# A change to a kernel

A Trainium2 kernel in raw Bass. Each change is traced through the code before it is run; then its result is given, and at the end why.

## The reference

~~~python
import numpy as np
import jax
import jax.numpy as jnp
def _softmax(x, axis=-1):
    return jax.nn.softmax(x, axis=axis)
def _gelu(x):
    return jax.nn.gelu(x, approximate=True)
def _silu(x):
    return jax.nn.silu(x)
def _sigmoid(x):
    return jax.nn.sigmoid(x)
def _layernorm(x, axis=-1, eps=1e-05):
    m = jnp.mean(x, axis=axis, keepdims=True)
    v = jnp.var(x, axis=axis, keepdims=True)
    return (x - m) / jnp.sqrt(v + eps)
def _scatter_add(tgt, idx, src, axis=0):
    return tgt.at[idx].add(src)
def _segment_sum(src, seg, n):
    return jax.ops.segment_sum(src, seg, n)
kernel_name = 'mk_rec_standalone_d1_rec_r8_7edb0b'
def setup_inputs(seed: int=0):
    np.random.seed(seed)
    _w = jnp.asarray
    def _rec_inputs():
        import jax
        import jax.numpy as jnp
        _rk = jax.random.key(seed)
        r_x = -0.000520686 + 1.00062 * jax.random.normal(jax.random.fold_in(_rk, 1), (512, 2, 1024), jnp.float32)
        return r_x
    r_x = _rec_inputs()
    def _L0_rec_setup():
        import jax, jax.numpy as jnp
        import numpy as np
        B, L, D, F = (1024, 2, 1024, 4096)
        key = jax.random.key(seed)
        k1, k2, k3 = jax.random.split(key, 3)
        scale = 1.0 / np.sqrt(D)
        x = jax.random.normal(k1, (B, L, D), dtype=jnp.float32)
        W_enc = jax.random.normal(k2, (L, D, F), dtype=jnp.float32) * scale
        b_enc = jnp.zeros((F,), dtype=jnp.float32)
        W_dec = jax.random.normal(k3, (L, F, D), dtype=jnp.float32) * scale
        b_dec = jnp.zeros((L, D), dtype=jnp.float32)
        return {'x': x, 'W_enc': W_enc, 'b_enc': b_enc, 'W_dec': W_dec, 'b_dec': b_dec}
    _L0_rec_all = _L0_rec_setup()
    _L0_rec_in = {k: v for k, v in _L0_rec_all.items() if k in ('W_enc', 'b_enc', 'W_dec', 'b_dec')}
    del _L0_rec_all
    return {'r_x': r_x, 'L0_rec_W_enc': _L0_rec_in['W_enc'], 'L0_rec_b_enc': _L0_rec_in['b_enc'], 'L0_rec_W_dec': _L0_rec_in['W_dec'], 'L0_rec_b_dec': _L0_rec_in['b_dec']}
def reference(r_x, L0_rec_W_enc, L0_rec_b_enc, L0_rec_W_dec, L0_rec_b_dec):
    import jax
    import jax.numpy as jnp
    def _L0_rec_ref(x, W_enc, b_enc, W_dec, b_dec):
        import jax, jax.numpy as jnp
        import numpy as np
        B, L, D, F = (1024, 2, 1024, 4096)
        f = jax.nn.relu(jnp.einsum('bld,ldf->bf', x, W_enc) + b_enc)
        x_hat = jnp.einsum('bf,lfd->bld', f, W_dec) + b_dec
        return x_hat
    y = _L0_rec_ref(r_x, L0_rec_W_enc, L0_rec_b_enc, L0_rec_W_dec, L0_rec_b_dec)
    return y
_drawn_inputs = setup_inputs
def setup_inputs(seed=0):
    import zlib
    import numpy as np
    out = dict(_drawn_inputs(seed))
    spreads = {'L0_rec_b_enc': (0.0, 0.1), 'L0_rec_b_dec': (0.0, 0.1)}
    factors = {}
    for name, (base, spread) in spreads.items():
        noise = np.random.default_rng([zlib.crc32(name.encode()), seed]).standard_normal(out[name].shape)
        drawn = base * np.exp(spread * noise) if base else spread * noise
        out[name] = jnp.asarray(drawn.astype(out[name].dtype))
    for name, factor in factors.items():
        out[name] = (out[name] * factor).astype(out[name].dtype)
    return out
~~~

## The kernel

This version passes the check below.

~~~python
from contextlib import ExitStack
import concourse.bass as bass
from concourse import mybir
def autoencoder_kernel(nc, xT, w_enc, b_enc, w_dec, b_dec, outT):
    F32 = mybir.dt.float32
    F32R = mybir.dt.float32r
    ACT = mybir.ActivationFunctionType
    ALU = mybir.AluOpType
    P = 128
    K, B = xT.shape
    LAYERS, F, D = w_dec.shape
    BANKS = 8
    W = BANKS * P
    ENC_K, DEC_K = K // P, F // P
    ENC_PASSES, DEC_PASSES = F // W, LAYERS * D // W
    assert D == W and B == 512
    SPLIT = 4
    RAW = 8
    AHEAD = SPLIT - 1
    assert ENC_K % RAW == 0 and DEC_K % RAW == 0 and RAW % SPLIT == 0
    PIECES = 4
    PIECE = W // PIECES
    WARM = 8
    ENC_ROUNDS, DEC_ROUNDS = ENC_K // RAW, DEC_K // RAW
    DEC_FIRST = ENC_PASSES * ENC_ROUNDS
    w_enc = w_enc.rearrange("l d f -> (l d) f")
    with ExitStack() as ctx:
        def sbuf(name, shape, dt=F32):
            return ctx.enter_context(nc.sbuf_tensor(name, shape, dt))
        def sem(name):
            return ctx.enter_context(nc.semaphore(name))
        x_sb = sbuf("x_sb", [P, ENC_K, B])
        f_sb = sbuf("f_sb", [P, DEC_K, B])
        w_raw = sbuf("w_raw", [P, RAW, W])
        w_hi = sbuf("w_hi", [P, SPLIT, W], F32R)
        w_lo = sbuf("w_lo", [P, SPLIT, W], F32R)
        v_hi = sbuf("v_hi", [P, SPLIT, B], F32R)
        v_lo = sbuf("v_lo", [P, SPLIT, B], F32R)
        out_sb = sbuf("out_sb", [P, BANKS, B])
        zeros = sbuf("zeros", [P, B], mybir.dt.bfloat16)
        b_enc_sb = sbuf("b_enc_sb", [P, DEC_K])
        b_dec_sb = sbuf("b_dec_sb", [P, DEC_PASSES * BANKS])
        sums = ctx.enter_context(nc.psum_tensor("sums", [P, BANKS, B], F32))
        w_loaded = [sem(f"w_loaded{s}") for s in range(RAW)]
        x_loaded = [sem(f"x_loaded{j}") for j in range(ENC_K)]
        bias_loaded = sem("bias_loaded")
        piece_loaded = [sem(f"piece_loaded{q}") for q in range(PIECES - 1)]
        hi_begun = sem("hi_begun")
        hi_helped = sem("hi_helped")
        lo_begun = sem("lo_begun")
        zeros_set = sem("zeros_set")
        hi_done = sem("hi_done")
        lo_done = sem("lo_done")
        tile_multiplied = sem("tile_multiplied")
        bank_drained = sem("bank_drained")
        stored = [sem(f"stored{m}") for m in range(BANKS)]
        block = ctx.enter_context(nc.Block())
        @block.sync
        def _(sp):
            def load_w(src, rounds, j):
                if type(rounds) is not int or rounds * RAW + j >= RAW:
                    sp.wait_ge(lo_done, rounds * RAW + (j - RAW + 1))
                sp.dma_start(w_raw[:, j % RAW, :], src).then_inc(w_loaded[j % RAW], 16)
            def store(h):
                for m in range(BANKS):
                    sp.wait_ge(bank_drained, (ENC_PASSES + h) * BANKS + m + 1)
                    row = (h * BANKS + m) * P
                    sp.dma_start(outT[row:row + P, :], out_sb[:, m, :]).then_inc(stored[m], 16)
            for j in range(ENC_K):
                sp.dma_start(x_sb[:, j, :], xT[j * P:(j + 1) * P, :]).then_inc(x_loaded[j], 16)
                if j > 0:
                    load_w(w_enc[j * P:(j + 1) * P, 0:W], 0, j)
                else:
                    for q in range(PIECES):
                        cols = slice(q * PIECE, (q + 1) * PIECE)
                        sp.dma_start(w_raw[:, 0, cols], w_enc[0:P, cols]).then_inc(
                            piece_loaded[q] if q < PIECES - 1 else w_loaded[0], 16)
            sp.dma_start(b_enc_sb[:], b_enc).then_inc(bias_loaded, 16)
            sp.dma_start(b_dec_sb[:], b_dec).then_inc(bias_loaded, 16)
            with sp.Fori(1, ENC_PASSES) as g:
                for j in range(ENC_K):
                    load_w(w_enc[j * P:(j + 1) * P, bass.ds(g * W, W)], g * ENC_ROUNDS, j)
            for h in range(DEC_PASSES):
                first = DEC_FIRST + h * DEC_ROUNDS
                for j in range(RAW):
                    load_w(w_dec[h, j * P:(j + 1) * P, :], first, j)
                if h > 0:
                    store(h - 1)
                with sp.Fori(1, DEC_ROUNDS) as r:
                    for j in range(RAW):
                        load_w(w_dec[h, bass.ds(r * (RAW * P) + j * P, P), :], r + first, j)
            store(DEC_PASSES - 1)
            for m in range(BANKS):
                sp.wait_ge(stored[m], DEC_PASSES * 16)
        @block.scalar
        def _(act):
            def hi(v, rounds, j):
                act.wait_ge(w_loaded[j % RAW], (rounds + (j // RAW + 1)) * 16)
                if type(rounds) is not int or rounds * RAW + j >= SPLIT:
                    act.wait_ge(tile_multiplied, rounds * (RAW * BANKS) + (j + 1 - SPLIT) * BANKS)
                nc.scalar.copy(v_hi[:, j % SPLIT, :], v)
                nc.scalar.copy(w_hi[:, j % SPLIT, :], w_raw[:, j % RAW, :]).then_inc(hi_done, 1)
            def hi_x(rounds, j):
                act.wait_ge(x_loaded[j], 16)
                hi(x_sb[:, j, :], rounds, j)
            def drain_encoder(g, rounds):
                act.wait_ge(bias_loaded, 32)
                for m in range(BANKS):
                    act.wait_ge(tile_multiplied, rounds * (RAW * BANKS) + (m + 1 - BANKS))
                    tile = g * BANKS + m
                    nc.scalar.activation(f_sb[:, bass.ds(tile, 1), :], sums[:, m:m + 1, :], ACT.Relu,
                                         bias=b_enc_sb[:, bass.ds(tile, 1)]).then_inc(bank_drained, 1)
            def drain_decoder(h):
                rounds = DEC_FIRST + (h + 1) * DEC_ROUNDS
                for m in range(BANKS):
                    act.wait_ge(tile_multiplied, rounds * (RAW * BANKS) + (m + 1 - BANKS))
                    if h > 0:
                        act.wait_ge(stored[m], h * 16)
                    tile = h * BANKS + m
                    nc.scalar.activation(out_sb[:, m, :], sums[:, m, :], ACT.Identity,
                                         bias=b_dec_sb[:, tile:tile + 1]).then_inc(bank_drained, 1)
            act.wait_ge(x_loaded[0], 16)
            nc.scalar.copy(v_hi[:, 0, 0:B // 2], x_sb[:, 0, 0:B // 2]).then_inc(hi_begun, 1)
            for q in range(1, PIECES):
                cols = slice(q * PIECE, (q + 1) * PIECE)
                act.wait_ge(piece_loaded[q] if q < PIECES - 1 else w_loaded[0], 16)
                nc.scalar.copy(w_hi[:, 0, cols], w_raw[:, 0, cols]).then_inc(
                    hi_begun if q < PIECES - 1 else hi_done, 1)
            for j in range(1, SPLIT):
                hi_x(0, j)
            with act.Fori(0, ENC_PASSES - 1) as g:
                for j in range(SPLIT, ENC_K):
                    hi_x(g * ENC_ROUNDS, j)
                for j in range(AHEAD):
                    hi_x((g + 1) * ENC_ROUNDS, j)
                drain_encoder(g, (g + 1) * ENC_ROUNDS)
                hi_x((g + 1) * ENC_ROUNDS, AHEAD)
            for j in range(SPLIT, ENC_K):
                hi_x((ENC_PASSES - 1) * ENC_ROUNDS, j)
            act.wait_ge(bank_drained, (ENC_PASSES - 1) * BANKS)
            for j in range(AHEAD):
                hi(f_sb[:, j, :], DEC_FIRST, j)
            drain_encoder(ENC_PASSES - 1, DEC_FIRST)
            act.wait_ge(bank_drained, ENC_PASSES * BANKS)
            for h in range(DEC_PASSES):
                first = DEC_FIRST + h * DEC_ROUNDS
                for j in range(AHEAD, RAW):
                    hi(f_sb[:, j, :], first, j)
                with act.Fori(1, DEC_ROUNDS) as r:
                    for j in range(RAW):
                        hi(f_sb[:, bass.ds(r * RAW + j, 1), :], r + first, j)
                if h + 1 < DEC_PASSES:
                    for j in range(AHEAD):
                        hi(f_sb[:, j, :], first + DEC_ROUNDS, j)
                drain_decoder(h)
        @block.vector
        def _(dve):
            def lo(v, rounds, j):
                dve.wait_ge(hi_done, rounds * RAW + (j + 1))
                nc.vector.tensor_tensor(v_lo[:, j % SPLIT, :], v, v_hi[:, j % SPLIT, :].bitcast(F32),
                                        ALU.subtract)
                nc.vector.tensor_tensor(w_lo[:, j % SPLIT, :], w_raw[:, j % RAW, :],
                                        w_hi[:, j % SPLIT, :].bitcast(F32),
                                        ALU.subtract).then_inc(lo_done, 1)
            nc.vector.memset(zeros[:], 0.0).then_inc(zeros_set, 1)
            dve.wait_ge(piece_loaded[0], 16)
            nc.vector.tensor_copy(w_hi[:, 0, 0:PIECE], w_raw[:, 0, 0:PIECE]).then_inc(hi_helped, 1)
            dve.wait_ge(x_loaded[0], 16)
            nc.vector.tensor_copy(v_hi[:, 0, B // 2:], x_sb[:, 0, B // 2:]).then_inc(hi_helped, 1)
            dve.wait_ge(hi_begun, 1)
            dve.wait_ge(hi_helped, 2)
            nc.vector.tensor_tensor(v_lo[:, 0, :], x_sb[:, 0, :], v_hi[:, 0, :].bitcast(F32),
                                    ALU.subtract).then_inc(lo_begun, 1)
            for q in range(PIECES):
                cols = slice(q * PIECE, (q + 1) * PIECE)
                if 0 < q < PIECES - 1:
                    dve.wait_ge(hi_begun, q + 1)
                elif q == PIECES - 1:
                    dve.wait_ge(hi_done, 1)
                nc.vector.tensor_tensor(w_lo[:, 0, cols], w_raw[:, 0, cols], w_hi[:, 0, cols].bitcast(F32),
                                        ALU.subtract).then_inc(lo_begun if q < PIECES - 1 else lo_done, 1)
            for j in range(1, ENC_K):
                lo(x_sb[:, j, :], 0, j)
            with dve.Fori(1, ENC_PASSES) as g:
                for j in range(ENC_K):
                    lo(x_sb[:, j, :], g * ENC_ROUNDS, j)
            for h in range(DEC_PASSES):
                first = DEC_FIRST + h * DEC_ROUNDS
                with dve.Fori(0, DEC_ROUNDS) as r:
                    for j in range(RAW):
                        lo(f_sb[:, bass.ds(r * RAW + j, 1), :], r + first, j)
        @block.tensor
        def _(pe):
            def multiply(rounds, j, start=False, stop=False, drained=None):
                pe.wait_ge(hi_done, rounds * RAW + (j + 1))
                pe.wait_ge(lo_done, rounds * RAW + (j + 1))
                s = j % SPLIT
                for m in range(BANKS):
                    if drained is not None:
                        pe.wait_ge(bank_drained, drained + (m + 1))
                    cols = slice(m * P, (m + 1) * P)
                    out = sums[:, m, :]
                    nc.tensor.matmul(out, w_hi[:, s, cols], v_hi[:, s, :], start=start, stop=False)
                    nc.tensor.matmul(out, w_hi[:, s, cols], v_lo[:, s, :], start=False, stop=False)
                    nc.tensor.matmul(out, w_lo[:, s, cols], v_hi[:, s, :], start=False,
                                     stop=stop).then_inc(tile_multiplied, 1)
            pe.wait_ge(zeros_set, 1)
            for _ in range(WARM):
                nc.tensor.matmul(sums[:, BANKS - 1, :], zeros[:, 0:P], zeros[:], start=True, stop=True)
            for m in range(BANKS):
                q = m * P // PIECE
                if m == 0:
                    pe.wait_ge(hi_helped, 2)
                if q < PIECES - 1:
                    pe.wait_ge(hi_begun, q + 1)
                else:
                    pe.wait_ge(hi_done, 1)
                cols = slice(m * P, (m + 1) * P)
                out = sums[:, m, :]
                nc.tensor.matmul(out, w_hi[:, 0, cols], v_hi[:, 0, :], start=True, stop=False)
                if m == 0:
                    pe.wait_ge(lo_begun, 1)
                nc.tensor.matmul(out, w_hi[:, 0, cols], v_lo[:, 0, :], start=False, stop=False)
                if q < PIECES - 1:
                    pe.wait_ge(lo_begun, q + 2)
                else:
                    pe.wait_ge(lo_done, 1)
                nc.tensor.matmul(out, w_lo[:, 0, cols], v_hi[:, 0, :], start=False,
                                 stop=False).then_inc(tile_multiplied, 1)
            with pe.Fori(0, ENC_PASSES) as g:
                for j in range(1, ENC_K):
                    multiply(g * ENC_ROUNDS, j, stop=j == ENC_K - 1)
                multiply((g + 1) * ENC_ROUNDS, 0, start=True, drained=g * BANKS)
            for h in range(DEC_PASSES):
                first = DEC_FIRST + h * DEC_ROUNDS
                if h > 0:
                    multiply(first, 0, start=True, drained=(ENC_PASSES + h - 1) * BANKS)
                for j in range(1, RAW):
                    multiply(first, j)
                with pe.Fori(1, DEC_ROUNDS - 1) as r:
                    for j in range(RAW):
                        multiply(r + first, j)
                for j in range(RAW):
                    multiply(first + DEC_ROUNDS - 1, j, stop=j == RAW - 1)
def kernel(r_x, L0_rec_W_enc, L0_rec_b_enc, L0_rec_W_dec, L0_rec_b_dec):
    import numpy as np
    import concourse.bacc as bacc
    from concourse.bass_utils import run_bass_kernel_spmd
    x, w_enc, b_enc, w_dec, b_dec = (np.asarray(a) for a in (
        r_x, L0_rec_W_enc, L0_rec_b_enc, L0_rec_W_dec, L0_rec_b_dec))
    batch, layers, width = x.shape
    arrays = {
        "xT": np.ascontiguousarray(x.reshape(batch, layers * width).T),
        "w_enc": np.ascontiguousarray(w_enc),
        "b_enc": np.ascontiguousarray(b_enc.reshape(-1, 128).T),
        "w_dec": np.ascontiguousarray(w_dec),
        "b_dec": np.ascontiguousarray(b_dec.reshape(-1, 128).T),
    }
    nc = bacc.Bacc("TRN2", target_bir_lowering=False, num_devices=1)
    args = [nc.dram_tensor(name, a.shape, mybir.dt.from_np(a.dtype), kind="ExternalInput").ap()
            for name, a in arrays.items()]
    out = nc.dram_tensor("outT", (layers * width, batch), mybir.dt.float32, kind="ExternalOutput").ap()
    autoencoder_kernel(nc, *args, out)
    result = run_bass_kernel_spmd(nc, [arrays], core_ids=[0])
    outT = result.results[0]["outT"]
    return np.ascontiguousarray(outT.T).reshape(batch, layers, width)
~~~

## The check

Each version is built for the chip and then run in the instruction-level simulator with its race detector on. The run must end, and the outputs must be finite and agree with the reference within bounds. A version can fail by a data race, a semaphore race, a deadlock, NaN or inf, wrong values, a read of memory that it has not written, or a refusal by the build. The simulator fills memory that was never written with NaN and refuses most reads of bytes that still belong to an earlier tile.

## Change 1, to the kernel above

~~~diff
--- before.py
+++ after.py
@@ -20,7 +20,7 @@
     assert ENC_K % RAW == 0 and DEC_K % RAW == 0 and RAW % SPLIT == 0
     PIECES = 4
     PIECE = W // PIECES
-    WARM = 8
+    WARM = 6
     ENC_ROUNDS, DEC_ROUNDS = ENC_K // RAW, DEC_K // RAW
     DEC_FIRST = ENC_PASSES * ENC_ROUNDS
     w_enc = w_enc.rearrange("l d f -> (l d) f")
@@ -54,6 +54,8 @@
         tile_multiplied = sem("tile_multiplied")
         bank_drained = sem("bank_drained")
         stored = [sem(f"stored{m}") for m in range(BANKS)]
+        right_drained = sem("right_drained")
+        right_stored = sem("right_stored")
         block = ctx.enter_context(nc.Block())
         @block.sync
         def _(sp):
@@ -61,8 +63,8 @@
                 if type(rounds) is not int or rounds * RAW + j >= RAW:
                     sp.wait_ge(lo_done, rounds * RAW + (j - RAW + 1))
                 sp.dma_start(w_raw[:, j % RAW, :], src).then_inc(w_loaded[j % RAW], 16)
-            def store(h):
-                for m in range(BANKS):
+            def store(h, tiles=BANKS):
+                for m in range(tiles):
                     sp.wait_ge(bank_drained, (ENC_PASSES + h) * BANKS + m + 1)
                     row = (h * BANKS + m) * P
                     sp.dma_start(outT[row:row + P, :], out_sb[:, m, :]).then_inc(stored[m], 16)
@@ -89,7 +91,10 @@
                 with sp.Fori(1, DEC_ROUNDS) as r:
                     for j in range(RAW):
                         load_w(w_dec[h, bass.ds(r * (RAW * P) + j * P, P), :], r + first, j)
-            store(DEC_PASSES - 1)
+            store(DEC_PASSES - 1, BANKS - 1)
+            sp.wait_ge(bank_drained, (ENC_PASSES + DEC_PASSES) * BANKS)
+            sp.dma_start(outT[outT.shape[0] - P:, 0:B // 2], out_sb[:, BANKS - 1, 0:B // 2]).then_inc(
+                stored[BANKS - 1], 16)
             for m in range(BANKS):
                 sp.wait_ge(stored[m], DEC_PASSES * 16)
         @block.scalar
@@ -117,7 +122,8 @@
                     if h > 0:
                         act.wait_ge(stored[m], h * 16)
                     tile = h * BANKS + m
-                    nc.scalar.activation(out_sb[:, m, :], sums[:, m, :], ACT.Identity,
+                    cols = slice(0, B // 2 if tile == DEC_PASSES * BANKS - 1 else B)
+                    nc.scalar.activation(out_sb[:, m, cols], sums[:, m, cols], ACT.Identity,
                                          bias=b_dec_sb[:, tile:tile + 1]).then_inc(bank_drained, 1)
             act.wait_ge(x_loaded[0], 16)
             nc.scalar.copy(v_hi[:, 0, 0:B // 2], x_sb[:, 0, 0:B // 2]).then_inc(hi_begun, 1)
@@ -153,6 +159,10 @@
                     for j in range(AHEAD):
                         hi(f_sb[:, j, :], first + DEC_ROUNDS, j)
                 drain_decoder(h)
+            act.wait_ge(right_drained, 1)
+            act.dma_start(outT[outT.shape[0] - P:, B // 2:], out_sb[:, BANKS - 1, B // 2:]).then_inc(
+                right_stored, 16)
+            act.wait_ge(right_stored, 16)
         @block.vector
         def _(dve):
             def lo(v, rounds, j):
@@ -189,10 +199,14 @@
                 with dve.Fori(0, DEC_ROUNDS) as r:
                     for j in range(RAW):
                         lo(f_sb[:, bass.ds(r * RAW + j, 1), :], r + first, j)
+            dve.wait_ge(tile_multiplied, (DEC_FIRST + DEC_PASSES * DEC_ROUNDS) * RAW * BANKS)
+            dve.wait_ge(stored[BANKS - 1], (DEC_PASSES - 1) * 16)
+            nc.vector.tensor_scalar(out_sb[:, BANKS - 1, B // 2:], sums[:, BANKS - 1, B // 2:],
+                                    b_dec_sb[:, DEC_PASSES * BANKS - 1:DEC_PASSES * BANKS], None,
+                                    ALU.add).then_inc(right_drained, 1)
         @block.tensor
         def _(pe):
             def multiply(rounds, j, start=False, stop=False, drained=None):
-                pe.wait_ge(hi_done, rounds * RAW + (j + 1))
                 pe.wait_ge(lo_done, rounds * RAW + (j + 1))
                 s = j % SPLIT
                 for m in range(BANKS):
~~~

### Trace

1. The hunks in order.
- `WARM = 8` becomes 6: fewer warm-up matmuls into bank 7.
- New semaphores `right_drained` and `right_stored`.
- `store(h, tiles=BANKS)` takes a count. The last call stores 7 tiles, then a separate SP DMA stores columns 0:256 of tile 7 and increments `stored[7]`.
- `drain_decoder` narrows the final activation (tile 15) to columns 0:256 of `sums` and `out_sb`.
- The scalar queue waits on `right_drained`, then stores columns 256:512 and waits on `right_stored`.
- The vector queue waits on `tile_multiplied` and `stored[7]`, then runs `tensor_scalar` from `sums[:, 7, 256:]` into `out_sb[:, 7, 256:]`.
- `multiply` on PE loses its `hi_done` wait.

2. Constants: K=2048, so ENC_K=16 and ENC_ROUNDS=2. F=4096 gives ENC_PASSES=4, DEC_K=32 and DEC_ROUNDS=4. LAYERS*D=2048 gives DEC_PASSES=2. DEC_FIRST=8. B//2=256.

3. Warm-up. All six matmuls use `start=True` on bank 7 after `zeros_set`. The real bank 7 group opens later with its own `start=True` on the same engine, so its contents are overwritten. The count changes no value.

4. Removed wait: can PE read `w_hi` or `v_hi` before ACT wrote it? For encoder tile j=1, PE waits `lo_done >= 2`. The second increment sits on the DVE `w_lo` subtract, which follows `dve.wait_ge(hi_done, 2)`. ACT's second `hi_done` increment is on the `w_hi` copy, after the `v_hi` copy. For a middle tile, rounds=8 and j=3, PE waits 68 and DVE waited `hi_done >= 68` first. The last tile is rounds=15, j=7: both values are 128. The counts coincide everywhere, because tile 0 also contributes one to each semaphore. The chain ACT, DVE, PE therefore replaces the direct wait. SP already relies on it, since `load_w` overwrites `w_raw` after `lo_done` alone although ACT also reads that slot.

5. Slot reuse. ACT still waits `tile_multiplied` at `(j+1-SPLIT)*BANKS` before rewriting a slot, and that increment is on the third matmul of each bank. The removed line took no part in this direction.

6. Final SP store. `bank_drained` totals 4*8 + 2*8 = 48, and SP waits (4+2)*8 = 48. The narrowed activation still increments by 1, so the wait is met. `stored[7]` gets 16 from `store(0)` and 16 from the new DMA, and the closing wait asks for 32. Tiles 0 to 6 get 16 in each of two calls. No count is short.

7. Right-half store. DVE increments `right_drained` once and ACT waits for 1. The DMA from ACT adds 16 and ACT waits for 16. The destination is rows 1920:2048, columns 256:512; SP's half is columns 0:256. These DRAM ranges are disjoint, and together they cover the tile. ACT reaches its wait after `drain_decoder(1)`, and DVE needs nothing from ACT after that point, so no cycle forms.

8. DVE's wait on `tile_multiplied` is (8 + 2*4)*8*8 = 1024. PE multiplies 64 encoder and 64 decoder tiles, eight increments each: 1024. ACT's own wait for m=7 is 16*64 + 7 + 1 - 8 = 1024. So PE is finished with bank 7 before either reader starts.

9. Is the old right half of `out_sb[:, 7, :]` still being stored? It was written in h=0 and read by `store(0)`. `dve.wait_ge(stored[BANKS - 1], 16)` waits for the full count. The next DMA on that semaphore is issued only after `bank_drained` 48, whose last increment comes after ACT itself waited `stored[7] >= 16`. An early partial completion of the second DMA cannot fill in for the first.

10. Does DVE have `b_dec_sb`? ACT waits `bias_loaded >= 32` in `drain_encoder`, and ACT's later `hi_done` increments lead through DVE's own waits. The bytes landed long before. The scalar is a `[P, 1]` fp32 SBUF operand, the one tensor input is PSUM and the output is fp32 SBUF. These are legal for VectorE. Column 15 exists, since `b_dec_sb` has 16 columns.

11. Who else touches bank 7 during the new DVE read? One bank is 512 fp32, and `sums[:, 7, :]` fills exactly bank 7. ACT runs `nc.scalar.activation(out_sb[:, m, cols], sums[:, m, cols], ...)` with m=7 and columns 0:256. DVE reads columns 256:512 of the same bank over all 128 partitions. The byte ranges are disjoint, but bank and all four quadrants are shared.

12. Is there an order between the two reads? ACT's waits before tile 15 are `tile_multiplied >= 1024` and `stored[7] >= 16`. DVE's are the same two. ACT does not wait on `right_drained` until after its activation, and DVE never waits on `bank_drained` for 48. Neither instruction precedes the other. Both become eligible on PE's last increment. ACT may still be draining bank 6, a 512-column activation; the page "PSUM — Partial Sum Buffer" in the Trainium skill makes reads against reads a collision on one bank and quadrant, disjoint columns included, with wrong data for the readers. A DVE read of 256 columns and an ACT read of 256 columns released together can overlap.

13. Do any other pairs share a bank? While ACT drains bank m, PE's `drained` wait keeps it out of that bank until the drain has incremented. DVE touches PSUM nowhere else. The bank 7 pair is the only one.

14. Weighing. Values, counts, slot order and operand legality all close. What remains is the unordered ACT and DVE access to bank 7, possible on the normal schedule since both wait for the same value. A checker that compares only bytes, or only pairs with a write, would let it through; the printed lines do not settle that. The forecast is a PSUM bank conflict at the final half-tile drain.

Verdict before the run: it fails with a data race (chance of passing: 42 in 100).

### Result

The version failed with a data race.

~~~text
PsumBankConflict: PSUM bank conflict (core 0): DVE READ(sums) and the earlier Activation READ(sums) both use PSUM bank 7, partitions 0-31, and nothing orders them: the earlier instruction is Activation instruction #306 and engine DVE is only synchronized with Activation instructions through #298.
Prior Instruction I-1220 : ACT Activation wait:S[stored7]>=16 out=[dt.float32@out_sb_set+3584:[[4096, 128], [1, 256]]] in=[dt.float32@sums_set+3584:[[4096, 128], [1, 256]], dt.float32@b_dec_sb_set+15:[[16, 128], [1, 1]], 1, 0] func=ActivationFunctionType.Identity  update:S[bank_drained]++1
Current Instruction I-1609 : DVE TensorScalarPtr wait:S[stored7]>=16 out=[dt.float32@out_sb_set+3840:[[4096, 128], [1, 256]]] in=[dt.float32@sums_set+3840:[[4096, 128], [1, 256]], dt.float32@b_dec_sb_set+15:[[16, 128], [1, 1]]] op0=AluOpType.add reverse0=False op1=AluOpType.bypass reverse1=False apply_transpose=False is_tensor_scalar_addr=False is_scalar_tensor_tensor=False is_tensor_tensor_scan=False negate_second_output=False  update:S[right_drained]++1
~~~

## Trying a fix

Steps 11 and 12 found it: ACT instruction I-1220 and DVE's I-1609 read columns 0:256 and 256:512 of `sums` in bank 7, unordered. A repair must order them; DVE waiting for `bank_drained` 48, ACT's last drain, does so and keeps both halves.

~~~diff
--- before.py
+++ after.py
@@ -202,4 +202,5 @@
             dve.wait_ge(tile_multiplied, (DEC_FIRST + DEC_PASSES * DEC_ROUNDS) * RAW * BANKS)
             dve.wait_ge(stored[BANKS - 1], (DEC_PASSES - 1) * 16)
+            dve.wait_ge(bank_drained, (ENC_PASSES + DEC_PASSES) * BANKS)
             nc.vector.tensor_scalar(out_sb[:, BANKS - 1, B // 2:], sums[:, BANKS - 1, B // 2:],
                                     b_dec_sb[:, DEC_PASSES * BANKS - 1:DEC_PASSES * BANKS], None,
~~~

The 48th increment of `bank_drained` sits on ACT's bank 7 activation, so DVE's read starts after that one completes. The total is 32 + 16 = 48, so the wait can be met, and ACT waits for `right_drained` only afterwards, so no cycle forms. SP's second increment of `stored[7]` remains ordered after the counted first one through ACT. The main risk is a hidden fault in the right-half store, which steps 7 and 9 leave unlikely. Chance of passing: 94 in 100.

The patched version passed the check.

The run confirms that the added wait orders the two reads and that the counts can be met; the patched version was not run on a chip. The patch cures the fault: DVE's half now starts after ACT's, so the change gives up the overlap of the two halves, while the split and both stores stay. DVE's waits on `tile_multiplied` and `stored[BANKS - 1]` became redundant. Ordering is not the only possible repair, as "must order them" above suggests: by the rule given below, a split by partitions, with each engine in its own quadrants of bank 7, would need no order between the reads; that was not run. No run tested `WARM = 6` alone.

## Why change 1 failed

The Trainium skill's "PSUM — Partial Sum Buffer" gives the rule: two engines on one bank and quadrant collide, reads against reads and disjoint columns included. Before the change ACT alone drained bank 7, after the last matmul.

A chip can meet this fault: that page reports error 1004 and wrong data for ScalarE reads overlapping VectorE reads. How far these two would overlap on a chip was not measured.

The trace in hindsight. Steps 11 and 12 decided it, and they hold: same bank, shared quadrants, the same two waits on both engines and no edge between them. The doubt in step 14, whether the checker looks at pairs of reads with disjoint bytes, is settled: it does. The `hi_done` wait of step 4 is still removed in the patched version, which passed.

To carry over. When a PSUM drain is split by columns between ScalarE and VectorE, check whether both halves lie in one bank and quadrant; waits on the same matmul count release both readers and do not order them against each other.
